# A change to a kernel

A Trainium2 kernel in raw Bass. Each change is traced through the code before it is run; then its result is given, and at the end why.

## The inputs

From the reference program:

~~~python
kernel_name = 'mk_macaron_d1_jaxref_r8_1e8380'
~~~

The reference program's inputs, by name, type and shape:

~~~text
L0_attn_x: float32 [32, 256, 128]
L0_attn_in_w1: float32 [512, 128]
L0_attn_conv_w1: float32 [256, 1, 4]
L0_attn_conv_b1: float32 [256]
L0_attn_xp_w1: float32 [40, 256]
L0_attn_dtp_w1: float32 [256, 8]
L0_attn_dtp_b1: float32 [256]
L0_attn_A_log1: float32 [256, 16]
L0_attn_Dvec1: float32 [256]
L0_attn_out_w1: float32 [128, 256]
L0_attn_in_w2: float32 [512, 128]
L0_attn_conv_w2: float32 [256, 1, 4]
L0_attn_conv_b2: float32 [256]
L0_attn_xp_w2: float32 [40, 256]
L0_attn_dtp_w2: float32 [256, 8]
L0_attn_dtp_b2: float32 [256]
L0_attn_A_log2: float32 [256, 16]
L0_attn_Dvec2: float32 [256]
L0_attn_out_w2: float32 [128, 256]
L0_ffn_gate_w: float32 [8, 128]
L0_ffn_wg: float32 [8, 512, 128]
L0_ffn_wu: float32 [8, 512, 128]
L0_ffn_wd: float32 [8, 128, 512]
~~~

## The kernel

This version passes the check below. Parts that the changes do not touch are left out, as marked.

~~~python
from contextlib import ExitStack
import concourse.bass as bass
from concourse import mybir
F32 = mybir.dt.float32
F32R = mybir.dt.float32r
I32 = mybir.dt.int32
U32 = mybir.dt.uint32
ALU = mybir.AluOpType
ACT = mybir.ActivationFunctionType
AX_X = mybir.AxisListType.X
P = 128
DMA = 16
EPS = 1e-5
DVE_PRE = [f"{s}{r}" for r in (0, 1) for s in ("lo", "delta")]
ACT_PRE = [f"{s}{r}" for r in (0, 1) for s in (
    "xc0_", "xc1_", "z0_", "z1_", "hi", "relu0_", "abs0_", "relu1_", "abs1_", "exp", "ln")]
PE_PRE = [f"{s}{r}" for r in (0, 1) for s in (
    "conv0_", "conv1_", "z0_", "z1_", "xdbl", "dt0_", "dt1_")]
DVE_NORM = ["stats", "aggr", "shift"]
# ... lines 20 to 26 stand in the diff
POOL_UNITS = (5, 8, 11, 14)
MUL_LEAD, SPREAD_LEAD, FETCH_C, FETCH_B, DECAY_LEAD, SUM_LAG = 3, 2, 3, 5, 3, 2
# ... lines 29 to 38 left out
def wait(eng, sem, value):
    if isinstance(value, int) and value <= 0:
        return
    eng.wait_ge(sem, value)
def macaron_kernel(nc, x, gateT, wgT, wuT, wdT, inT, xpT, dtpT, chan, outT, ident, tri, e_rank,
                   e_reset, tile_rank, dest, pad, out):
    T, D = x.shape
    L = 256
    NT = T // P
    NP = T // (2 * L)
    E = gateT.shape[1]
    I = wgT.shape[1] // E
    IC = I // P
# ... lines 52 to 59 left out
    S = 2
    W = S * L
    G = 4
    NG = NT // G
    HT = 2
    TP = HT * P
    TILES = -(-(2 * T + E * (TP - 1)) // TP)
# ... lines 67 to 74 stand in the diff
        def sb(name, shape, dt=F32):
            return ctx.enter_context(nc.sbuf_tensor(name, shape, dt))
        def sem(name):
            return ctx.enter_context(nc.semaphore(name))
        X = sb("X", [P, NT, D])
        wgu = sb("wgu", [P, 2 * E * I])
        wg_sb, wu_sb = wgu[:, 0:E * I], wgu[:, E * I:2 * E * I]
        wd_sb = sb("wd_sb", [P, E * IC, D])
# ... lines 83 to 91 left out
        id_sb = sb("id_sb", [P, P])
        tri_sb = sb("tri_sb", [P, P])
# ... lines 94 to 104 stand in the diff
        MV = sb("MV", [P, G, 2])
        shift = sb("shift", [P, G])
        xn4 = sb("xn4", [P, G, D])
        st = sb("st", [P, G, 6])
# ... lines 109 to 112 left out
        wt = sb("wt", [P, 2, NT])
        rank_sb = sb("rank_sb", [P, E])
        er_sb = sb("er_sb", [P, E * NT])
        tn_sb = sb("tn_sb", [1, TILES])
        I1 = sb("I1", [P, 2, NT])
# ... lines 118 to 124 stand in the diff
        CW = C * W
        BUF = R * (3 * CW + W) + 3 * CW
        buf = sb("buf", [P, BUF])
        PARTS = 2 * TP + 2 * TP + 4 * I + 4 * I
        with nc.sbuf_tensor("parts", [P, PARTS], F32R) as parts:
            pass
        over = sb("over", [P, (R + 1) * CW])
# ... lines 132 to 138 stand in the diff
        w_lo = parts[:, 4 * TP + 4 * I:].rearrange("p (b w) -> p b w", w=2 * I)
        wd_e = carve(1040, 4 * IC * D).rearrange("p (b w) -> p b w", w=IC * D)
# ... lines 141 to 149 stand in the diff
        CS = carve(13360, E * NT)
        ST = carve(13872, NT * 6).rearrange("p (t k) -> p t k", k=6)
# ... lines 152 to 159 stand in the diff
        Cs = carve(2 * R * CW, R * W).rearrange("p (b w) -> p b w", b=R)
        rest = R * (2 * CW + W)
        prod = carve(rest, 2 * CW).rearrange("p (b w) -> p b w", b=2)
        Bs = carve(rest + 2 * CW, 2 * W).rearrange("p (b w) -> p b w", b=2)
        tmp = over[:, R * CW:(R + 1) * CW]
        xnT = carve(rest + 3 * CW, 2 * W).rearrange("p (b s t) -> p b s t", b=2, s=S)
# ... lines 166 to 175 left out
        pairs = [ctx.enter_context(nc.psum_tensor(f"bank{2 * i}_{2 * i + 1}", [P, 1024], F32)) for i in range(4)]
# ... lines 177 to 200 stand in the diff
                             (rank_sb[:, :], e_rank), (er_sb[:, :], e_reset), (tn_sb[:, :], tile_rank),
                             (dest_sb[:, :, :], dest)]:
                sp.dma_start(dst, src).then_inc(s["loaded_s"], DMA)
            for j in range(4):
# ... lines 205 to 212 stand in the diff
                             (dtp_sb[BC:BC + RK, :, :], dtpT.rearrange("r k n -> k r n")),
                             (dtp_sb[LOW + BC:, :, :], dtpT.rearrange("r k n -> k r n")),
# ... lines 215 to 242 stand in the diff
                sp.wait_ge(s["pair_added"], 2 * p)
                sp.sem_inc(s["fetch_turn"], 1)
                sp.dma_start(y_pair[:, :, :, :], y_rows(p)).then_inc(s["y_pair_in"], DMA)
            def store_rows(u, r):
                sp.wait_ge(s["bc_copied"], u + 1)
                sp.dma_start(rows[r, :, :], bc_out[:, :]).then_inc(s["bc_stored"], DMA)
            def fetch_C(u, r, n):
                if n == 0:
                    sp.wait_ge(s["bc_stored"], (u + 1) * DMA)
                    sp.sem_inc(s["fetch_turn"], 1)
                wait(sp, s["hC_ready"], u * NS + n + 1 - R)
                sp.dma_start(Cs[:, n % R, :], rows[r, NS + n:NS + n + 1, :].broadcast_to([P, W])
                             ).then_inc(s[f"C_in{n % R}"], DMA)
            def fetch_B(u, r, n):
                j = POOL_UNITS.index(n)
                wait(sp, s["pool_mul_done"], pool_before(u, n) - 1)
# ... lines 259 to 279 left out
            for p in range(1, NP - 1):
                pair_rows(p, False)
            pair_rows(NP - 1, True)
# ... lines 283 to 289 stand in the diff
                    if g >= 4:
                        sp.wait_ge(s["comb_done"], g - 3)
                    sp.dma_start(y_in[:, g % 4, :, :, :], y_rows(g)).then_inc(s[f"y_in{g % 4}"], DMA)
                if g >= 3:
                    h = g - 3
                    sp.wait_ge(s["comb_done"], h + 1)
                    sp.dma_start(out[h * G * P:(h + 1) * G * P, :].rearrange("(t p) d -> p t d", p=P),
                                 X[:, h * G:(h + 1) * G, :]).then_inc(s["stored"], DMA)
            sp.wait_ge(s["stored"], NG * DMA)
        @block.gpsimd
        def _(pool):
# ... lines 301 to 340 stand in the diff
                pool.sem_inc(s["rstd_turn"], 1)
                pool.tensor_scalar(ve[:, 0:G], MV[:, :, 1], EPS, None, ALU.add).then_inc(s["vareps_pre"], 1)
                pool.wait_ge(s["vareps_pre"], p + 1)
                pool.tensor_tensor(rs[:, 0:G], ve[:, 0:G], half[:, 0:G], ALU.pow).then_inc(s["rstd_pre"], 1)
            def product(p, r, n):
                u = p * 2 + r
                j = POOL_UNITS.index(n)
                turn = pool_before(u, n)
# ... lines 349 to 351 left out
                else:
                    wait(pool, s["scan_done1"], (u - 1) * NS + POOL_UNITS[j - 2] + 1)
# ... lines 354 to 358 left out
            def times_C(p, r, n):
# ... lines 360 to 365 left out
                pool.tensor_tensor(hC[:, b, :].rearrange("p (c w) -> p c w", c=C),
                                   hs[:, b, :].rearrange("p (c w) -> p c w", c=C),
                                   Cs[:, b, :].unsqueeze(1).broadcast_to([P, C, W]),
                                   ALU.mult).then_inc(s["hC_ready"], 1)
            def pair(p, first, last):
                for r in range(2):
                    for n in range(NS):
# ... lines 373 to 381 left out
                                rstd(p + 1)
# ... lines 383 to 389 stand in the diff
                pool.tensor_tensor(xt, xt, y_pair[:, :, k, :], ALU.add).then_inc(s["pair_added"], 1)
            def size_times_input(p, r):
                pool.wait_ge(s["dve_pre"], done(DVE_PRE, f"delta{r}", p))
                pool.tensor_tensor(du[r], delta[r], xc[r], ALU.mult).then_inc(s["du_done"], 1)
# ... lines 394 to 403 left out
        def _(dve):
            V = nc.vector
            seq = [0]
            def chain(ins, name="route_dve", count=0):
                if name == "route_dve":
                    seq[0] += 1
                    count = seq[0]
                ins.then_inc(s[name], 1)
                dve.wait_ge(s[name], count)
            dve.wait_ge(s["loaded_s"], 7 * DMA)
# ... lines 414 to 419 stand in the diff
                        ins = V.bn_stats(ST[:, bass.ds(g * G + t, 1), :], X[:, bass.ds(g * G + t, 1), :])
                    ins.then_inc(s["stats_done"], 1)
# ... lines 422 to 428 stand in the diff
                    chain(V.tensor_tensor(mean[:, q], ST[:, q, 1], ST[:, q, 4], ALU.add))
                    chain(V.tensor_tensor(ve[:, q], ST[:, q, 1], ST[:, q, 4], ALU.subtract))
                    chain(V.tensor_scalar(mean[:, q], mean[:, q], 0.5, None, ALU.mult))
                    chain(V.scalar_tensor_tensor(out=ve[:, q], in0=ve[:, q], scalar=0.25, in1=ve[:, q],
# ... lines 433 to 436 left out
                    V.tensor_scalar(ve[:, q], ve[:, q], EPS, None, ALU.add).then_inc(s["vareps_done"], 1)
                def normalise(g, rows):
                    for t in range(G):
                        ins = V.tensor_scalar(rows[:, t:t + 1, :], X[:, bass.ds(g * G + t, 1), :],
# ... lines 441 to 449 stand in the diff
                        moments(j + 1)
                    if m == 1 and j == 0:
# ... lines 452 to 466 stand in the diff
                    one = O12[:, k, :, :]
                    chain(V.tensor_reduce(best[:, k, :], LG[:, :, :], AX_X, ALU.max))
                    chain(V.tensor_tensor(one, LGe, best[:, k, :].unsqueeze(1).broadcast_to([P, E, NT]),
                                          ALU.is_equal))
# ... lines 471 to 479 left out
                dve.wait_ge(s["route_act"], m + 1)
# ... lines 481 to 484 left out
                dve.wait_ge(s["route_pe"], 2 * m + 2)
# ... lines 486 to 494 left out
                chain(V.tensor_tensor(CS[:, :], CS[:, :], tot, ALU.subtract))
                chain(V.tensor_tensor(CS[:, :], CS[:, :], bank[6][:, 0:E * NT], ALU.add))
                chain(V.tensor_tensor(CS3, CS3, cnt[:, 3, :].unsqueeze(2).broadcast_to([P, E, NT]), ALU.add))
# ... lines 498 to 532 stand in the diff
                    V.tensor_tensor(x_lo[:, b, :], bank[6][:, 0:TP], x_hi[:, b, :].bitcast(F32),
                                    ALU.subtract).then_inc(s["xlo_dve"], 1)
                def expert_of(i):
                    return dve.value_load(te[0:1, bass.ds(i, 1)], min_val=0, max_val=E - 1)
                def low_w(i, q, e):
                    dve.wait_ge(s["whi_act"], m * TILES + i + 1)
                    wait(dve, s["up_pe"], 2 * (m * TILES + i) - 2)
# ... lines 540 to 542 left out
                    wait(dve, s["down_pe"], m * TILES + i - 3)
                    V.tensor_copy(wd_e[:, q, :].rearrange("p (c d) -> p c d", d=D),
                                  wd_sb[:, bass.ds(e * IC, IC), :]).then_inc(s["wlo_dve"], 1)
                def hidden(i, b, h):
                    H = 2 * (m * TILES + i) + h
                    dve.wait_ge(s["silu_act"], H + 1)
                    dve.wait_ge(s["up_pe"], H + 1)
                    wait(dve, s["down_pe"], m * TILES + i - 1)
                    V.tensor_tensor(hid[:, b, h * 2 * TP:(h + 1) * 2 * TP], sg[:, h, :], bank[2 + h][:, :],
                                    ALU.mult).then_inc(s["hid_dve"], 1)
                def four(k):
                    for q in range(4):
                        i = k * 4 + q
                        more = not (isinstance(i, int) and i == TILES - 1)
# ... lines 557 to 563 stand in the diff
                        hidden(i, q % 2, 1)
                dve.wait_ge(s["loaded_w"], (3 + 2 * m) * DMA)
# ... lines 566 to 568 left out
                with dve.Fori(1, TILES // 4 - 1) as k:
# ... lines 570 to 579 stand in the diff
            dve.wait_ge(s["loaded_m"], 6 * DMA)
            for r in range(2):
                for c in range(C):
                    ins = V.tensor_tensor(tap_diag[:, r * C + c, :, :],
# ... lines 584 to 587 left out
            for r in range(2):
                for c in range(C):
                    cols = slice(c * P, (c + 1) * P)
                    ins = V.tensor_tensor(tapW[:, r, :, cols], bank[r * C + c].rearrange("p (j d) -> p j d", j=KW),
# ... lines 592 to 594 left out
            V.tensor_scalar(negA[:, :, :, :], negA[:, :, :, :], -1.0, None, ALU.mult).then_inc(s["negA_done"], 1)
# ... lines 596 to 607 left out
                dve.sem_inc(s["aggr_turn"], 1)
# ... lines 609 to 612 left out
                dve.sem_inc(s["aggr_turn"], 1)
# ... lines 614 to 633 left out
            def gate(u, r):
                dve.wait_ge(s["y_done"], (u + 1) * NS)
                wait(dve, s["pe_post"], u)
                for c in range(C):
                    ins = V.tensor_tensor(gat[:, c * W:(c + 1) * W], bank[4 + c], zs[r][:, c * W:(c + 1) * W], ALU.mult)
# ... lines 639 to 648 left out
            def scan(p, r, n):
# ... lines 650 to 653 left out
                if on_pool(n):
                    turn = pool_before(u, n)
# ... lines 656 to 663 left out
                else:
                    turn = vector_before(u, n)
# ... lines 666 to 709 left out
            dve.wait_ge(s["hC_ready"], 2 * NP * NS)
            dve.wait_ge(s["res_done"], 2 * NP - 1)
            moe(1)
# ... lines 713 to 747 stand in the diff
                def high_x(i, b):
                    act.wait_ge(s["turned_pe"], m * TILES + i + 1)
                    wait(act, s["up_pe"], 2 * (m * TILES + i) - 2)
                    A.activation(x_hi[:, b, :], bank[6][:, 0:TP], ACT.Copy).then_inc(s["xhi_act"], 1)
                def expert_of(i):
                    return act.value_load(te[0:1, bass.ds(i, 1)], min_val=0, max_val=E - 1)
                def high_w(i, b, e):
                    wait(act, s["up_pe"], 2 * (m * TILES + i) - 2)
                    wait(act, s["wlo_dve"], m * TILES + i - 1)
                    for k, w in ((0, wg_sb), (1, wu_sb)):
                        ins = A.activation(w_hi[:, b, k * I:(k + 1) * I], w[:, bass.ds(e * I, I)], ACT.Copy)
                    ins.then_inc(s["whi_act"], 1)
                def silu(i, h):
                    H = 2 * (m * TILES + i) + h
                    act.wait_ge(s["gate_pe"], H + 1)
                    wait(act, s["hid_dve"], H - 1)
                    A.activation(sg[:, h, :], bank[h][:, :], ACT.Silu).then_inc(s["silu_act"], 1)
# ... lines 765 to 775 stand in the diff
                        more = not (isinstance(i, int) and i == TILES - 1)
# ... lines 777 to 784 left out
                act.wait_ge(s["loaded_w"], (3 + 2 * m) * DMA)
# ... lines 786 to 793 left out
            act.wait_ge(s["loaded_m"], 6 * DMA)
            A.activation(negA[:, :, :, :], ch[:, :, :, ALOG:ALOG + NS], ACT.Exp).then_inc(s["expA_done"], 1)
# ... lines 796 to 798 left out
            def normalise(p):
                act.wait_ge(s["dve_norm"], done(DVE_NORM, "shift", p))
                wait(act, s["xt_pre"], p)
                for t in range(G):
# ... lines 803 to 808 stand in the diff
                src = bank[7].rearrange("p (s t) -> p s t", s=S)
                A.activation(xnT[:, 0, :, :], src, ACT.Copy).then_inc(s["act_norm"], 1)
                A.activation(xnT[:, 1, :, ::-1], src, ACT.Copy).then_inc(s["act_norm"], 1)
            def silus(p, r):
# ... lines 813 to 848 left out
            def decay_to_bank(p, r, n):
                for c in range(C):
                    act.wait_ge(s[f"scan_done{c}"], p * 2 * NS + r * NS + n)
                    A.activation(bank[c], delta[r][:, c * W:(c + 1) * W], ACT.Exp,
                                 scale=negA[:, r, c, n:n + 1]).then_inc(s[f"dP_ready{c}"], 1)
            def pair(p, first, last):
                for r in range(2):
                    pv, rv = (p, 1) if r == 0 else (p + 1, 0)
                    prep = not (last and r == 1)
                    for n in range(NS):
# ... lines 859 to 869 left out
                        if n == ACT_AT["hi"]:
                            split_hi(pv, rv)
                        if n == ACT_AT["parts"]:
# ... lines 873 to 889 stand in the diff
            for p in range(1, NP - 1):
                pair(p, False, False)
            pair(NP - 1, False, True)
            act.wait_ge(s["res_done"], 2 * NP)
            moe(1)
        @block.tensor
        def _(pe):
            M = nc.tensor
# ... lines 898 to 935 stand in the diff
                    ins.then_inc(s["turned_pe"], 1)
                def product(bk, b, at):
# ... lines 938 to 943 left out
                def gate(i, b, h):
                    H = 2 * (m * TILES + i) + h
                    if h == 0:
                        pe.wait_ge(s["xlo_dve"], m * TILES + i + 1)
                        pe.wait_ge(s["wlo_dve"], m * TILES + i + 1)
                    wait(pe, s["silu_act"], H - 1)
                    product(bank[h], b, h * 2 * P).then_inc(s["gate_pe"], 1)
# ... lines 951 to 1032 left out
            def spread(p, r, n):
                turn = vector_before(p * 2 + r, n)
# ... lines 1035 to 1109 left out
def kernel(**inputs):
# ... lines 1111 to 1115 left out
    T, D = x.shape[0] * x.shape[1], x.shape[2]
    wg, wu, wd = a["ffn_wg"], a["ffn_wu"], a["ffn_wd"]
    E, I, _ = wg.shape
    NT, IC = T // P, I // P
# ... lines 1120 to 1160 left out
        args.append(nc.dram_tensor(name, v.shape, mybir.dt.from_np(v.dtype), kind="ExternalInput").ap())
# ... lines 1162 to 1165 left out
~~~

## The check

Each version is built for the chip and then run in the instruction-level simulator with its race detector on. The run must end, and the outputs must be finite and agree with the reference within bounds. A version can fail by a data race, a semaphore race, a deadlock, NaN or inf, wrong values, a read of memory that it has not written, or a refusal by the build. The simulator fills memory that was never written with NaN and refuses most reads of bytes that still belong to an earlier tile. The race detector takes semaphore waits and drains, with what follows from them, as order. Queue order serves between TensorE's matmuls and transposes, except in the row-tile case below; on another engine it does not order a compute instruction's write after an earlier compute instruction's read, whatever the distance. It also counts as data races, when nothing orders them, two engines on one PSUM bank and 32-partition quadrant, reads included; two matmuls from different row tiles of one tiling mode into one bank and quadrant; and two Pool instructions in which different Q7 cores both read or both write the same 16 partitions, the cores being counted from each operand's start partition. A wait on an engine's compute instruction covers its earlier compute instructions. Most reads of SBUF or PSUM bytes last written under another tensor's name are refused, padding included.

## Change 1, to the kernel above

~~~diff
--- before.py
+++ after.py
@@ -20,7 +20,7 @@
 ACT_NORM = ["xn", "xnT", "xnTrev"]
 DVE_AT = {"gate": 2, "stats": 5, "lo": 8, "res": 8, "shift": 9, "size": 12}
 POOL_AT = {"first": 0, "second": 1, "rstd": 7, "du": 13}
-ACT_AT = {"silus": 4, "hi": 7, "parts": 10, "ln": 11, "xn": 12, "xnT": 15}
+ACT_AT = {"silus": 4, "hi": 7, "parts": 10, "ln": 11, "xn": 12, "scale": 13, "xnT": 15}
 PE_AT = {"conv": 0, "z": 5, "xdbl": 6, "out": 7, "dt": 9, "xt": 13}
 SP_AT = {"pair": 3, "rows": 9}
 NSTATE = 16
@@ -67,8 +67,7 @@
     TILES = -(-TILES // 4) * 4
     assert D == P and C == 2 and I == 512 and W == 512 and NG == NP and NG % 2 == 0
     CONV, CB, DTB, DSK, ALOG = 0, 4, 5, 6, 7
-    DX = D + 2
-    xs = nc.dram_tensor("slot_rows", [TILES * TP, DX], F32, kind="Internal").ap()
+    xn_rows = nc.dram_tensor("token_rows", [T, D], F32, kind="Internal").ap()
     rows = nc.dram_tensor("state_rows", [2, 2 * NS, W], F32, kind="Internal").ap()
     yt = nc.dram_tensor("token_outputs", [2 * T + 4 * TP, D], F32, kind="Internal").ap()
     with ExitStack() as ctx:
@@ -94,11 +93,11 @@
         ones_sb = sb("ones_sb", [P, P])
         half = sb("half", [P, NT])
         dest_sb = sb("dest_sb", [P, NT, 2])
-        pad_row = sb("pad_row", [P, DX])
+        pad_sb = sb("pad_sb", [P, 1])
+        iota_sb = sb("iota_sb", [P, TILES * HT])
+        slot_out = sb("slot_out", [P, TILES * HT], U32)
+        slot_token = sb("slot_token", [P, TILES * HT], I32)
         y_pair = sb("y_pair", [P, G, 2, D])
-        ids = sb("ids", [P, 4, HT], U32)
-        padding = sb("padding", [P, HT])
-        slot_wt = sb("slot_wt", [P, 4, HT])
         sel = sb("sel", [ROWS, BC], F32R)
         assert 8 * C * W <= 2 * E * I
         unit = [wgu[:, k * C * W:(k + 1) * C * W] for k in range(8)]
@@ -118,7 +117,6 @@
         cnt = sb("cnt", [P, 4, E])
         cnti = sb("cnti", [P, 2, E], I32)
         SLf = sb("SLf", [P, 2, NT])
-        SL = sb("SL", [P, NT, 2], U32)
         tef = sb("tef", [1, TILES])
         te = sb("te", [1, TILES], I32)
         R = 4
@@ -132,7 +130,7 @@
         assert PARTS <= (R + 1) * CW
         def carve(at, n):
             return buf[:, at:at + n]
-        xin = carve(0, 4 * HT * DX).rearrange("p (b h d) -> p b h d", h=HT, d=DX)
+        xin = carve(0, 4 * HT * D).rearrange("p (b h d) -> p b h d", h=HT, d=D)
         x_hi = parts[:, 0:2 * TP].rearrange("p (b d) -> p b d", d=TP)
         x_lo = parts[:, 2 * TP:4 * TP].rearrange("p (b d) -> p b d", d=TP)
         w_hi = parts[:, 4 * TP:4 * TP + 4 * I].rearrange("p (b w) -> p b w", w=2 * I)
@@ -141,9 +139,16 @@
         sg = carve(3088, 2 * 2 * TP).rearrange("p (b w) -> p b w", w=2 * TP)
         hid = carve(4112, 2 * IC * TP).rearrange("p (b w) -> p b w", w=IC * TP)
         yo = carve(6160, 4 * HT * D).rearrange("p (b h d) -> p b h d", h=HT, d=D)
-        rowsA = carve(7184, 4 * G * DX).rearrange("p (b k t d) -> p b k t d", k=2, t=G, d=DX)
+        rowsN = carve(7184, 4 * G * D).rearrange("p (b t d) -> p b t d", t=G, d=D)
         xnTr = carve(9264, 2 * G * P).rearrange("p (b d) -> p b d", d=G * P)
-        rowsN = carve(10288, 2 * G * D).rearrange("p (b t d) -> p b t d", t=G, d=D)
+        COLS, RING_P, RING_C = TILES * HT, 8, 7
+        part_of = carve(10288, 2 * NT).rearrange("p (k t) -> p k t", k=2)
+        col_of = carve(10416, 2 * NT).rearrange("p (k t) -> p k t", k=2)
+        dest1 = carve(10544, 2 * NT).rearrange("p (k t) -> p k t", k=2)
+        pad_out = carve(10672, COLS)
+        empty = carve(10816, COLS)
+        hot_col = carve(3088, RING_C * COLS).rearrange("p (b c) -> p b c", c=COLS)
+        hot_part = carve(4112, RING_P * P).rearrange("p (b c) -> p b c", c=P)
         LG = carve(11312, NT * E).rearrange("p (t e) -> p t e", e=E)
         O12 = carve(11824, 2 * E * NT).rearrange("p (k e t) -> p k e t", k=2, e=E)
         MK = carve(12848, E * NT).rearrange("p (e t) -> p e t", e=E)
@@ -152,8 +157,8 @@
         tc8 = buf[0:1, 14256:14256 + TILES * E].rearrange("p (t e) -> p t e", e=E)
         assert 14256 + TILES * E <= BUF
         y_in = carve(0, 8 * G * D).rearrange("p (b t k d) -> p b t k d", t=G, k=2, d=D)
-        ZEROED = 4 * DMA
-        idx = sb("idx", [P, 2, 2 * G], U32)
+        SLi = carve(10960, 2 * NT).bitcast(I32).rearrange("p (k t) -> p k t", k=2)
+        SLp = carve(11088, 2 * NT).bitcast(I32).rearrange("p (k t) -> p k t", k=2)
         dA = over[:, 0:R * CW].rearrange("p (b c s t) -> p b c s t", b=R, c=C, s=S)
         hs = carve(0, R * CW).rearrange("p (b w) -> p b w", b=R)
         hC = carve(R * CW, R * CW).rearrange("p (b w) -> p b w", b=R)
@@ -177,24 +182,18 @@
         bank = [pairs[i // 2][:, (i % 2) * 512:(i % 2 + 1) * 512] for i in range(8)]
         B_bank = bank[2:4]
         names = """
-            scatter_turn fetch_turn rstd_turn out_turn aggr_turn loaded_x0 loaded_x1 loaded_x2 loaded_x3 loaded_s loaded_m
-            loaded_w zeroed pad_in pad_done y_pair_in y_in0 y_in1 y_in2 y_in3 ids_done consts
+            fetch_turn rstd_turn out_turn aggr_turn loaded_x0 loaded_x1 loaded_x2 loaded_x3 loaded_s loaded_m
+            loaded_w pad_in y_pair_in y_scaled y_in0 y_in1 y_in2 y_in3 consts xn_stored iota_done iota_copied
+            hot_pe hot_p hot_c list_done ids_ready
             stats_done dve_norm act_norm xt_pre vareps_done rstd_done xn_done xt_done xnT_done
-            logit_done logits_act route_dve route_pe route_act stage_done scat0 scat1 xin0 xin1 xin2
-            xin3 st0 st1 st2 st3 turned_pe xhi_act xlo_dve whi_act wlo_dve pad_found gate_pe up_pe
+            logit_done logits_act route_dve route_pe route_act xin0 xin1 xin2
+            xin3 st0 st1 st2 st3 turned_pe xhi_act xlo_dve whi_act wlo_dve gate_pe up_pe
             silu_act hid_dve down_pe yo_act comb_done comb_first stored diff_done mask_done slots_done
             experts_done expA_done pair_added dtp_zeroed diag_ready taps_spread taps_ready skip_ready gated du_done dve_pre
             act_pre pe_pre vareps_pre rstd_pre res_done pe_post negA_done bcB_ready bc_copied bc_stored C_in0 C_in1 C_in2 C_in3 B_in0 B_in1 dA_ready
             dP_ready0 dP_ready1 mul_done pool_mul_done scan_done0 scan_done1 hC_ready y_done""".split()
         s = {n: sem(n) for n in names}
         block = ctx.enter_context(nc.Block())
-        NITER = NG // 2
-        def clear_slots(eng):
-            eng.wait_ge(s["pad_done"], 1)
-            n = TILES * HT // 4
-            for a in range(4):
-                eng.dma_start(xs[a * n * P:(a + 1) * n * P, :].rearrange("(t p) d -> p t d", p=P),
-                              pad_row[:, :].unsqueeze(1).broadcast_to([P, n, DX])).then_inc(s["zeroed"], DMA)
         @block.sync
         def _(sp):
             for dst, src in [(id_sb[:, :], ident), (tri_sb[:, :], tri), (gate_sb[:, :], gateT),
@@ -205,8 +204,12 @@
                 t0, t1 = j * NT // 4, (j + 1) * NT // 4
                 sp.dma_start(X[:, t0:t1, :], x[t0 * P:t1 * P, :].rearrange("(t p) d -> p t d", p=P)
                              ).then_inc(s[f"loaded_x{j}"], DMA)
-            for dst, src in [(wg_sb, wgT), (wu_sb, wuT), (wd_sb[:, :, :], wdT)]:
-                sp.dma_start(dst, src).then_inc(s["loaded_w"], DMA)
+            def store_tokens(m, g):
+                sp.wait_ge(s["xn_done"], m * NG + g + 1)
+                sp.dma_start(xn_rows[g * G * P:(g + 1) * G * P, :].rearrange("(t p) d -> p t d", p=P),
+                             rowsN[:, g % 4, :, :]).then_inc(s["xn_stored"], DMA)
+            for g in range(NG):
+                store_tokens(0, g)
             sp.wait_ge(s["dtp_zeroed"], 1)
             for dst, src in [(in_sb[:, :, :], inT.rearrange("r p n -> p r n")),
                              (xp_sb[:, :, :, :], xpT.rearrange("r p c n -> p r c n")),
@@ -215,28 +218,11 @@
                              (ch[:, :, :, :], chan.rearrange("r p c n -> p r c n")),
                              (out_sb[:, :, :, :], outT.rearrange("r p c n -> p r c n"))]:
                 sp.dma_start(dst, src).then_inc(s["loaded_m"], DMA)
-            def load_slots(m, i, b):
-                wait(sp, s["turned_pe"], m * TILES + i - 3)
-                wait(sp, s["ids_done"], m * TILES + i - 3)
-                sp.dma_start(xin[:, b, :, :], xs[bass.ds(i * TP, TP), :].rearrange("(h p) d -> p h d", h=HT)
-                             ).then_inc(s[f"xin{b}"], DMA)
-            def experts(m):
-                sp.wait_ge(s["scat0"], (m + 1) * NG // 2 * 2 * G * DMA)
-                sp.wait_ge(s["scat1"], (m + 1) * NG // 2 * 2 * G * DMA)
-                for i in range(4):
-                    load_slots(m, i, i)
-                with sp.Fori(1, TILES // 4) as k:
-                    for b in range(4):
-                        load_slots(m, k * 4 + b, b)
             def outputs_there(m):
                 for b in range(4):
                     sp.wait_ge(s[f"st{b}"], (m + 1) * TILES // 4 * HT * DMA)
             def y_rows(g):
                 return yt[bass.ds(g * (2 * G * P), 2 * G * P), :].rearrange("(t p k) d -> p t k d", p=P, k=2)
-            experts(0)
-            for b in range(4):
-                sp.wait_ge(s[f"xin{b}"], TILES // 4 * DMA)
-            clear_slots(sp)
             outputs_there(0)
             sp.dma_start(y_pair[:, :, :, :], y_rows(0)).then_inc(s["y_pair_in"], DMA)
             def load_pair(p):
@@ -283,7 +269,8 @@
             sp.wait_ge(s["gated"], 2 * NP)
             sp.dma_start(wg_sb, wgT).then_inc(s["loaded_w"], DMA)
             sp.dma_start(wu_sb, wuT).then_inc(s["loaded_w"], DMA)
-            experts(1)
+            for g in range(NG):
+                store_tokens(1, g)
             outputs_there(1)
             for g in range(NG + 3):
                 if g < NG:
@@ -301,40 +288,42 @@
             pool.memset(ones_sb[:, :], 1.0).then_inc(s["consts"], 1)
             pool.memset(half[:, :], -0.5).then_inc(s["consts"], 1)
             pool.memset(dtp_sb[:, :, :], 0.0).then_inc(s["dtp_zeroed"], 1)
-            pool.memset(pad_row[:, 0:D], 0.0).then_inc(s["consts"], 1)
-            pool.memset(pad_row[:, D + 1:DX], 0.0).then_inc(s["consts"], 1)
-            pool.dma_start(pad_row[:, D:D + 1], pad).then_inc(s["pad_in"], DMA)
-            pool.wait_ge(s["consts"], 4)
-            pool.wait_ge(s["pad_in"], DMA)
-            pool.sem_inc(s["pad_done"], 1)
+            pool.dma_start(pad_sb[:, :], pad).then_inc(s["pad_in"], DMA)
             def moe(m):
                 for j in range(4):
                     cols = slice(j * NT // 4, (j + 1) * NT // 4)
                     pool.wait_ge(s["vareps_done"], m * 4 + j + 1)
                     pool.tensor_tensor(rs[:, cols], ve[:, cols], half[:, cols], ALU.pow).then_inc(s["rstd_done"], 1)
-                pool.wait_ge(s["zeroed"], (m + 1) * ZEROED)
-                def scatter(g, b):
-                    pool.wait_ge(s["stage_done"], m * NG + g + 1)
-                    pool.sem_inc(s["scatter_turn"], 1)
-                    for t in range(G):
-                        for k in range(2):
-                            pool.indirect_dma_start(
-                                out=xs[:, :], out_offset=bass.IndirectOffsetOnAxis(
-                                    ap=idx[:, b, 2 * t + k:2 * t + k + 1], axis=0),
-                                in_=rowsA[:, b, k, t, :], in_offset=None).then_inc(s[f"scat{b}"], DMA)
-                with pool.Fori(0, NITER) as i:
-                    for b in range(2):
-                        scatter(i * 2 + b, b)
-                def put_outputs(k, q):
-                    pool.wait_ge(s["yo_act"], m * TILES + k * 4 + q + 1)
+                pool.wait_ge(s["iota_copied"], 1)
+                pool.wait_ge(s["slots_done"], m + 1)
+                for j in range(2 * NT):
+                    wait(pool, s["hot_pe"], m * 2 * NT + j - RING_P + 1)
+                    pool.tensor_scalar(hot_part[:, j % RING_P, :], iota_sb[:, 0:P], part_of[:, j % 2, j // 2:j // 2 + 1],
+                                       None, ALU.is_equal).then_inc(s["hot_p"], 1)
+                def get_tokens(i):
+                    wait(pool, s["turned_pe"], m * TILES + i - 3)
                     pool.sem_inc(s["out_turn"], 1)
                     for h in range(HT):
                         pool.indirect_dma_start(
-                            out=yt[:, :], out_offset=bass.IndirectOffsetOnAxis(ap=ids[:, q, h:h + 1], axis=0),
-                            in_=yo[:, q, h, :], in_offset=None).then_inc(s[f"st{q}"], DMA)
-                with pool.Fori(0, TILES // 4) as k:
-                    for q in range(4):
-                        put_outputs(k, q)
+                            out=xin[:, i % 4, h, :], out_offset=None, in_=xn_rows[:, :],
+                            in_offset=bass.IndirectOffsetOnAxis(ap=slot_token[:, i * HT + h:i * HT + h + 1], axis=0)
+                        ).then_inc(s[f"xin{i % 4}"], DMA)
+                def put_outputs(i):
+                    pool.wait_ge(s["yo_act"], m * TILES + i + 1)
+                    pool.sem_inc(s["out_turn"], 1)
+                    for h in range(HT):
+                        pool.indirect_dma_start(
+                            out=yt[:, :], out_offset=bass.IndirectOffsetOnAxis(
+                                ap=slot_out[:, i * HT + h:i * HT + h + 1], axis=0),
+                            in_=yo[:, i % 4, h, :], in_offset=None).then_inc(s[f"st{i % 4}"], DMA)
+                pool.wait_ge(s["xn_stored"], (m + 1) * NG * DMA)
+                pool.wait_ge(s["ids_ready"], m + 1)
+                for i in range(4):
+                    get_tokens(i)
+                for i in range(TILES):
+                    if i + 4 < TILES:
+                        get_tokens(i + 4)
+                    put_outputs(i)
             moe(0)
             def rstd(p):
                 pool.wait_ge(s["dve_norm"], done(DVE_NORM, "aggr", p))
@@ -383,7 +372,7 @@
                         if n == POOL_AT["du"] and not (last and r == 1):
                             size_times_input(p + r, 1 - r)
             def combine(p, k):
-                pool.wait_ge(s["y_pair_in"], (p + 1) * DMA)
+                pool.wait_ge(s["y_scaled"], p + 1)
                 wait(pool, s["pair_added"], 2 * p + k)
                 pool.sem_inc(s["out_turn"], 1)
                 xt = X[:, bass.ds(p * G, G), :]
@@ -414,6 +403,7 @@
             dve.wait_ge(s["consts"], 2)
             V.tensor_copy(sel[0:LOW, :], id_sb[0:LOW, 0:BC])
             chain(V.tensor_copy(sel[LOW:ROWS, :], id_sb[LOW:ROWS, LOW:LOW + BC]))
+            iota = bank[5][:, 0:COLS]
             def moe(m):
                 def stats(g):
                     for t in range(G):
@@ -422,7 +412,7 @@
                 def moments(j):
                     if m == 0:
                         dve.wait_ge(s[f"loaded_x{j}"], DMA)
-                    with dve.Fori(j * NG // 4, (j + 1) * NG // 4) as g:
+                    for g in range(j * NG // 4, (j + 1) * NG // 4):
                         stats(g)
                     dve.wait_ge(s["stats_done"], m * NG + (j + 1) * NG // 4)
                     q = slice(j * NT // 4, (j + 1) * NT // 4)
@@ -441,9 +431,10 @@
                                               mean[:, bass.ds(g * G + t, 1)], rs[:, bass.ds(g * G + t, 1)],
                                               ALU.subtract, ALU.mult)
                     return ins
-                def normalise_for_logits(g, b):
-                    wait(dve, s["xt_done"], m * NG + g - 1)
-                    normalise(g, rowsN[:, b, :, :]).then_inc(s["xn_done"], 1)
+                def normalise_for_logits(g):
+                    wait(dve, s["xt_done"], m * NG + g - 3)
+                    wait(dve, s["xn_stored"], (m * NG + g - 3) * DMA)
+                    normalise(g, rowsN[:, g % 4, :, :]).then_inc(s["xn_done"], 1)
                 moments(0)
                 for j in range(4):
                     if j < 3:
@@ -452,15 +443,18 @@
                         post_residual(2 * NP - 1, NP - 1, 1)
                         dve.wait_ge(s["res_done"], 2 * NP)
                     dve.wait_ge(s["rstd_done"], m * 4 + j + 1)
-                    lo, hi = j * NITER // 4, (j + 1) * NITER // 4
-                    if j == 0:
-                        for b in range(2):
-                            normalise_for_logits(b, b)
-                        lo = 1
-                    if lo < hi:
-                        with dve.Fori(lo, hi) as i:
-                            for b in range(2):
-                                normalise_for_logits(i * 2 + b, b)
+                    for g in range(j * NG // 4, (j + 1) * NG // 4):
+                        normalise_for_logits(g)
+                dve.wait_ge(s["iota_done"], m + 1)
+                if m == 0:
+                    V.tensor_copy(iota_sb[:, :], iota).then_inc(s["iota_copied"], 1)
+                chain(V.tensor_copy(slot_token[:, :], iota))
+                chain(V.tensor_scalar(slot_token[:, :], slot_token[:, :], 7, None, ALU.bitwise_and))
+                chain(V.tensor_copy(pad_out, slot_token[:, :]))
+                dve.wait_ge(s["pad_in"], DMA)
+                chain(V.tensor_scalar(pad_out, pad_out, float(P), pad_sb[:, 0:1], ALU.mult, ALU.add))
+                chain(V.tensor_scalar(pad_out, pad_out, 1.0, None, ALU.add))
+                chain(V.tensor_scalar(dest1, dest_sb[:, :, :].rearrange("p t k -> p k t"), 1.0, None, ALU.add))
                 dve.wait_ge(s["logits_act"], (m + 1) * NG)
                 LGe = LG[:, :, :].rearrange("p t e -> p e t")
                 for k in range(2):
@@ -498,35 +492,28 @@
                 for k in range(2):
                     chain(V.tensor_tensor(O12[:, k, :, :], O12[:, k, :, :], CS3, ALU.mult))
                     chain(V.tensor_reduce(SLf[:, k, :], O12[:, k, :, :].rearrange("p e t -> p t e"), AX_X, ALU.add))
-                chain(V.tensor_copy(SL[:, :, :], SLf[:, :, :].rearrange("p k t -> p t k")), "slots_done", m + 1)
+                chain(V.tensor_copy(SLi[:, :, :], SLf[:, :, :]))
+                chain(V.tensor_scalar(SLp[:, :, :], SLi[:, :, :], P - 1, None, ALU.bitwise_and))
+                chain(V.tensor_copy(part_of, SLp[:, :, :]), "slots_done", m + 1)
+                chain(V.tensor_scalar(SLp[:, :, :], SLi[:, :, :], P.bit_length() - 1, None, ALU.logical_shift_right))
+                chain(V.tensor_copy(col_of, SLp[:, :, :]))
+                for j in range(2 * NT):
+                    at = (slice(None), j % 2, slice(j // 2, j // 2 + 1))
+                    wait(dve, s["hot_pe"], m * 2 * NT + j - RING_C + 1)
+                    V.tensor_scalar(hot_col[:, j % RING_C, :], iota, col_of[at], dest1[at],
+                                    ALU.is_equal, ALU.mult).then_inc(s["hot_c"], 1)
                 chain(V.tensor_tensor(tc8[:, :, :], tn_sb[:, :].unsqueeze(2).broadcast_to([1, TILES, E]),
                                       cnt[0:1, 1, :].unsqueeze(1).broadcast_to([1, TILES, E]), ALU.is_ge))
                 chain(V.tensor_reduce(tef[:, :], tc8[:, :, :], AX_X, ALU.add))
                 chain(V.tensor_scalar(te[:, :], tef[:, :], float(E - 1), None, ALU.min), "experts_done", m + 1)
-                def stage(g, b, k):
-                    wait(dve, s[f"scat{b}"], (m * NITER + k) * 2 * G * DMA)
-                    for k in range(2):
-                        normalise(g, rowsA[:, b, k, :, 0:D])
-                    V.tensor_copy(rowsA[:, b, :, :, D], dest_sb[:, bass.ds(g * G, G), :].rearrange("p t k -> p k t"))
-                    V.tensor_copy(rowsA[:, b, :, :, D + 1], wt[:, :, bass.ds(g * G, G)])
-                    V.tensor_copy(idx[:, b, :], SL[:, bass.ds(g * G, G), :].rearrange("p t k -> p (t k)")
-                                  ).then_inc(s["stage_done"], 1)
-                for b in range(2):
-                    stage(b, b, 0)
-                with dve.Fori(1, NITER) as i:
-                    for b in range(2):
-                        stage(i * 2 + b, b, i)
-                def slot_columns(i, q, k):
-                    dve.wait_ge(s[f"xin{q}"], (m * (TILES // 4) + k + 1) * DMA)
-                    wait(dve, s[f"st{q}"], (m * (TILES // 4) + k) * HT * DMA)
-                    V.tensor_copy(slot_wt[:, q, :], xin[:, q, :, D + 1])
-                    wait(dve, s["ids_done"], m * TILES + i)
-                    for h in range(HT):
-                        ins = V.tensor_scalar(padding[:, h:h + 1], xin[:, q, h, D:D + 1], float(2 * T),
-                                              float((q * HT + h) * P), ALU.is_ge, ALU.mult)
-                    ins.then_inc(s["pad_found"], 1)
-                    dve.wait_ge(s["pad_found"], m * TILES + i + 1)
-                    V.tensor_tensor(ids[:, q, :], xin[:, q, :, D], padding[:, :], ALU.add).then_inc(s["ids_done"], 1)
+                slots = bank[4][:, 0:COLS]
+                dve.wait_ge(s["hot_pe"], (m + 1) * 2 * NT)
+                V.tensor_scalar(slot_token[:, :], slots, 1.0, -1.0, ALU.max, ALU.add)
+                chain(V.tensor_scalar(empty, slots, 0.5, None, ALU.is_lt))
+                V.tensor_scalar(slot_token[:, :], slot_token[:, :], 1, None, ALU.logical_shift_right)
+                chain(V.tensor_tensor(empty, empty, pad_out, ALU.mult))
+                chain(V.scalar_tensor_tensor(out=slot_out[:, :], in0=slots, scalar=-1.0, in1=empty,
+                                             op0=ALU.add, op1=ALU.add), "ids_ready", m + 1)
                 def low_x(i, b):
                     dve.wait_ge(s["xhi_act"], m * TILES + i + 1)
                     wait(dve, s["up_pe"], 2 * (m * TILES + i) - 2)
@@ -557,7 +544,6 @@
                         if more:
                             e = expert_of(i + 1)
                             low_x(i + 1, (q + 1) % 2)
-                        slot_columns(i, q, k)
                         if more:
                             low_w(i + 1, (q + 1) % 4, e)
                         hidden(i, q % 2, 0)
@@ -570,10 +556,12 @@
                     four(k)
                 four(TILES // 4 - 1)
             def combine(g, rows):
-                xt = X[:, bass.ds(g * G, G), :]
                 for k in range(2):
-                    V.tensor_tensor(xt, xt, rows[:, :, k, :], ALU.add).then_inc(
-                        s["comb_done" if k else "comb_first"], 1)
+                    for t in range(G):
+                        xt = X[:, bass.ds(g * G + t, 1), :].rearrange("p t d -> p (t d)")
+                        ins = V.scalar_tensor_tensor(out=xt, in0=rows[:, t, k, :], scalar=wt[:, k, bass.ds(g * G + t, 1)],
+                                                     in1=xt, op0=ALU.mult, op1=ALU.add)
+                    ins.then_inc(s["comb_done" if k else "comb_first"], 1)
                     if k == 0:
                         dve.wait_ge(s["comb_first"], g + 1)
             moe(0)
@@ -713,35 +701,30 @@
             def combine_group(g, b, k):
                 dve.wait_ge(s[f"y_in{b}"], (k + 1) * DMA)
                 combine(g, y_in[:, b, :, :, :])
-            with dve.Fori(0, NG // 4) as k:
-                for b in range(4):
-                    combine_group(k * 4 + b, b, k)
+            for g in range(NG):
+                combine_group(g, g % 4, g // 4)
             dve.wait_ge(s["comb_done"], NG)
         @block.scalar
         def _(act):
             A = nc.scalar
             def moe(m):
-                def evacuate(g, b):
+                def evacuate(g):
                     act.wait_ge(s["xt_done"], m * NG + g + 1)
                     wait(act, s["logit_done"], m * NG + g - 1)
-                    A.activation(xnTr[:, b, :], bank[b][:, :], ACT.Copy).then_inc(s["xnT_done"], 1)
-                def copy_logits(g, b):
+                    A.activation(xnTr[:, g % 2, :], bank[g % 2], ACT.Copy).then_inc(s["xnT_done"], 1)
+                def copy_logits(g):
                     act.wait_ge(s["logit_done"], m * NG + g + 1)
-                    A.activation(LG[:, bass.ds(g * G, G), :], bank[4 + b][:, 0:G * E].rearrange("p (t e) -> p t e", e=E),
+                    A.activation(LG[:, g * G:(g + 1) * G, :],
+                                 bank[4 + g % 2][:, 0:G * E].rearrange("p (t e) -> p t e", e=E),
                                  ACT.Copy).then_inc(s["logits_act"], 1)
-                evacuate(0, 0)
+                evacuate(0)
                 if m == 0:
-                    clear_slots(act)
-                for b in range(2):
-                    evacuate(b + 1, 1 - b)
-                    copy_logits(b, b)
-                with act.Fori(1, NITER - 1) as i:
-                    for b in range(2):
-                        evacuate(i * 2 + b + 1, 1 - b)
-                        copy_logits(i * 2 + b, b)
-                evacuate(NG - 1, 1)
-                copy_logits(NG - 2, 0)
-                copy_logits(NG - 1, 1)
+                    for dst, src in [(wg_sb, wgT), (wu_sb, wuT), (wd_sb[:, :, :], wdT)]:
+                        act.dma_start(dst, src).then_inc(s["loaded_w"], DMA)
+                for g in range(NG):
+                    if g + 1 < NG:
+                        evacuate(g + 1)
+                    copy_logits(g)
                 act.wait_ge(s["diff_done"], m + 1)
                 A.activation(SLf[:, 1, :], SLf[:, 0, :], ACT.Exp).then_inc(s["route_act"], 1)
                 act.wait_ge(s["experts_done"], m + 1)
@@ -765,11 +748,8 @@
                 def copy_out(i, q, k):
                     act.wait_ge(s["down_pe"], m * TILES + i + 1)
                     wait(act, s[f"st{q}"], (m * (TILES // 4) + k) * HT * DMA)
-                    act.wait_ge(s["ids_done"], m * TILES + i + 1)
-                    for h in range(HT):
-                        ins = A.activation(yo[:, q, h, :], bank[7][:, h * D:(h + 1) * D], ACT.Copy,
-                                           scale=slot_wt[:, q, h:h + 1])
-                    ins.then_inc(s["yo_act"], 1)
+                    A.activation(yo[:, q, :, :], bank[7][:, 0:HT * D].rearrange("p (h d) -> p h d", h=HT),
+                                 ACT.Copy).then_inc(s["yo_act"], 1)
                 def four(k):
                     for q in range(4):
                         i = k * 4 + q
@@ -803,6 +783,13 @@
                     ins = A.activation(xn4[:, t, :], X[:, bass.ds(p * G + t, 1), :].rearrange("p t d -> p (t d)"),
                                        ACT.Identity, bias=shift[:, t:t + 1], scale=rs[:, t:t + 1])
                 ins.then_inc(s["act_norm"], 1)
+            def scale_outputs(p):
+                act.wait_ge(s["y_pair_in"], (p + 1) * DMA)
+                for t in range(G):
+                    for k in range(2):
+                        ins = A.activation(y_pair[:, t, k, :], y_pair[:, t, k, :], ACT.Copy,
+                                           scale=wt[:, k, p * G + t:p * G + t + 1])
+                ins.then_inc(s["y_scaled"], 1)
             def normT(p):
                 act.wait_ge(s["xt_pre"], p + 1)
                 wait(act, s["pe_pre"], done(PE_PRE, "z1_1", p - 1))
@@ -873,17 +860,21 @@
                             softplus_parts(pv, rv)
                         if n == ACT_AT["ln"]:
                             log1pexp(pv, rv)
+                        if r == 1 and n == ACT_AT["scale"] and p + 2 < NP:
+                            scale_outputs(p + 2)
                         if r == 0 and not last:
                             if n == ACT_AT["xn"]:
                                 normalise(p + 1)
                             if n == ACT_AT["xnT"]:
                                 normT(p + 1)
+            scale_outputs(0)
             normalise(0)
             normT(0)
             silus(0, 0)
             split_hi(0, 0)
             softplus_parts(0, 0)
             log1pexp(0, 0)
+            scale_outputs(1)
             for n in range(DECAY_LEAD):
                 decay(0, 0, n)
             pair(0, True, False)
@@ -898,38 +889,42 @@
             pe.wait_ge(s["loaded_s"], 7 * DMA)
             pe.wait_ge(s["consts"], 2)
             def moe(m):
-                def turn(g, b):
+                def turn(g):
                     pe.wait_ge(s["xn_done"], m * NG + g + 1)
                     wait(pe, s["xnT_done"], m * NG + g - 1)
                     for t in range(G):
-                        ins = M.transpose(bank[b][:, t * P:(t + 1) * P], rowsN[:, b, t, :], id_sb[:, :])
+                        ins = M.transpose(bank[g % 2][:, t * P:(t + 1) * P], rowsN[:, g % 4, t, :], id_sb[:, :])
                     ins.then_inc(s["xt_done"], 1)
-                def logits(g, b):
+                def logits(g):
                     pe.wait_ge(s["xnT_done"], m * NG + g + 1)
                     wait(pe, s["logits_act"], m * NG + g - 1)
                     for t in range(G):
-                        ins = M.matmul(bank[4 + b][:, t * E:(t + 1) * E], xnTr[:, b, t * P:(t + 1) * P],
+                        ins = M.matmul(bank[4 + g % 2][:, t * E:(t + 1) * E], xnTr[:, g % 2, t * P:(t + 1) * P],
                                        gate_sb[:, :], start=True, stop=True)
                     ins.then_inc(s["logit_done"], 1)
-                turn(0, 0)
-                for b in range(2):
-                    turn(b + 1, 1 - b)
-                    logits(b, b)
-                with pe.Fori(1, NITER - 1) as i:
-                    for b in range(2):
-                        turn(i * 2 + b + 1, 1 - b)
-                        logits(i * 2 + b, b)
-                turn(NG - 1, 1)
-                logits(NG - 2, 0)
-                logits(NG - 1, 1)
+                turn(0)
+                for g in range(NG):
+                    if g + 1 < NG:
+                        turn(g + 1)
+                    logits(g)
+                pe.wait_ge(s["logits_act"], (m + 1) * NG)
+                M.matmul(bank[5][:, 0:P], ones_sb[:, :], tri_sb[:, :], start=True, stop=True)
+                M.matmul(bank[5][:, P:COLS], ones_sb[:, :], tri_sb[:, 0:COLS - P], start=True, stop=False)
+                M.matmul(bank[5][:, P:COLS], ones_sb[:, :], ones_sb[:, 0:COLS - P], start=False,
+                         stop=True).then_inc(s["iota_done"], 1)
                 pe.wait_ge(s["mask_done"], m + 1)
                 flat = MK[:, :, :].rearrange("p e t -> p (e t)")
                 M.matmul(bank[6][:, 0:E * NT], tri_sb[:, :], flat, start=True, stop=True).then_inc(s["route_pe"], 1)
                 M.matmul(bank[7][:, 0:E * NT], ones_sb[:, :], flat, start=True, stop=True).then_inc(s["route_pe"], 1)
+                for j in range(2 * NT):
+                    pe.wait_ge(s["hot_p"], m * 2 * NT + j + 1)
+                    pe.wait_ge(s["hot_c"], m * 2 * NT + j + 1)
+                    M.matmul(bank[4][:, 0:COLS], hot_part[:, j % RING_P, :], hot_col[:, j % RING_C, :],
+                             start=(j == 0), stop=(j == 2 * NT - 1)).then_inc(s["hot_pe"], 1)
                 pe.wait_ge(s["experts_done"], m + 1)
                 pe.wait_ge(s["loaded_w"], (3 + 2 * m) * DMA)
                 def turn_slots(i, q, k):
-                    pe.wait_ge(s[f"xin{q}"], (m * (TILES // 4) + k + 1) * DMA)
+                    pe.wait_ge(s[f"xin{q}"], (m * (TILES // 4) + k + 1) * HT * DMA)
                     wait(pe, s["xlo_dve"], m * TILES + i)
                     for h in range(HT):
                         ins = M.transpose(bank[6][:, h * P:(h + 1) * P], xin[:, q, h, 0:D], id_sb[:, :])
~~~

### Trace

1. The hunks in order.
- ACT_AT gains "scale": 13. `xs` becomes DRAM `xn_rows` [T, D].
- `pad_row`, `ids`, `padding`, `slot_wt`, `SL` and `idx` go; `pad_sb`, `iota_sb`, `slot_out` and `slot_token` come.
- Carves: `xin` narrows to D, `rowsN` moves to 7184 with four slots; `part_of`, `col_of`, `dest1`, `pad_out`, `empty`, `hot_col`, `hot_part`, `SLi` and `SLp` are new.
- Semaphores: `xn_stored`, `iota_*`, `hot_*`, `ids_ready` and `y_scaled` are new; `zeroed`, `scat*`, `ids_done` and `stage_done` go.
- SP: `store_tokens` replaces slot loads and clearing; weight loads move to the ACT queue.
- Pool: builds `hot_part`, gathers tokens into `xin`, scatters outputs; `combine` waits on `y_scaled`.
- DVE: four-slot normalise, one-hot columns, slot lists, weighted final `combine`.
- ACT: unscaled `copy_out`, new `scale_outputs`.
- PE: iota in bank 5, slot list in bank 4, `xin` counts times HT.

2. Sizes. The carve spacing gives 2·NT = 128, so NT = 64, T = 8192, NG = 16, and E = 8 from `LG` (512). TILES = ceil((16384 + 2040)/256) = 72, COLS = 144. `rowsN` spans 7184..9232, below `xnTr` at 9264..10288. Then `part_of`..10416, `col_of`..10544, `dest1`..10672, `pad_out`..10816, `empty`..10960, `SLi`..11088, `SLp`..11216, below `LG` at 11312. `hot_col` ends at 4096, `hot_part` at 5136, `xin` at 1024. No live carves overlap. All are one tensor `buf`, so names agree.

3. Is the iota right? `ones_sb` against `tri_sb` gives column sums, c for a strict prefix matrix, as the rank product on `flat` implies. Columns 128..143: a start=True matmul, then start=False adding 128. The Trainium skill says `first_mm` clears bits, not data, over the bank, so columns 0..127 survive and the third matmul accumulates. `copy_logits` reads of bank 5 are finished: `pe.wait_ge(s["logits_act"], (m + 1) * NG)`. Closed.

4. Is the slot list right? Slot = col·128 + part; the matmul sums hot_part[token, part]·(dest+1) over 128 `j`. Unique slots give dest+1, empty ones 0. `slot_token` = (max(v,1)−1)>>1 is the token, since `y_rows` has row token·2+k. `slot_out` = v−1 + empty·(pad + (c&7)·128 + 1), the old padding formula, as q·HT+h = c mod 8. The chained `empty` instruction waits past the earlier `slot_token` write before the shift. Values are finite and consistent.

5. Rings for the one-hots. DVE at j = 7 waits `hot_pe` ≥ 1, Pool at j = 8 waits ≥ 1, each the matmul that read the reused slot; at j = 127 the waits are 121 and 120. For m = 1 the base is 128. PE waits both `hot_p` and `hot_c`. `part_of` reaches Pool through `slots_done`, `iota_sb` through `iota_copied`. Later `sg` and `hid` writes follow PE results issued after the hot matmuls. Closed.

6. Gather and outputs. `get_tokens(4)` waits `turned_pe` ≥ 1. PE waits xin (18m + k + 1)·32, and the next pair of DMAs for that slot comes only after the turn, so the count is unambiguous. The first gather waits `xn_stored` ≥ 256, all sixteen stores. The old index lists are read by DMAs whose `st` completions SP collects before the next pass. Closed.

7. `scale_outputs(p + 2)` waits `y_pair_in` (p+3)·16. SP's `load_pair` waits `pair_added` 2p, so only one such load is in flight. ACT's in-place result reaches `combine` through `y_scaled`. The exact SP and Pool placement is left out; POOL_AT 0/1, SP_AT 3 and ACT 13 in the later half fit the preloads of 0 and 1. No cycle is shown.

8. Final `combine`: sixteen row operations, the last of each k raising one semaphore; k = 1 waits `comb_first` ≥ g+1, covering earlier ones. `wt` is [P,1] per token column, a legal scalar operand. Closed.

9. `rowsN` reuse. SP runs `for g in range(NG): store_tokens(0, g)`, each `sp.wait_ge(s["xn_done"], m * NG + g + 1)` followed by a DMA adding 16 to the single `xn_stored`. Does anything make store g+1 wait for store g to finish? No: SP waits only on `xn_done`. DVE can fill groups 0..3 without any `xn_stored` wait (g−3 ≤ 0), so stores 0, 1, 2 and 3 may all be in flight.

10. At g = 4 DVE executes `wait(dve, s["xn_stored"], (m * NG + g - 3) * DMA)`, a wait for 16, meaning that store 0 has finished reading slot 0. The sixteen may instead come from store 1 or from parts of several stores. The Trainium skill on DMA states that completion is not FIFO per issuing engine, and that two in-flight DMAs sharing a semaphore can fill each other's count. `xt_done` ≥ 1 covers PE's read only, not the DMA's. At g = 10 the wait is 112 with stores 6..9 possibly open; at g = 15 it is 192 with 11..14 open.

11. Could the passing code's pattern show this to be accepted? Its shared waits differ: `loaded_s` and `loaded_m` wait for full totals, `loaded_x0..3`, `y_in0..3`, `C_in0..3` and `st0..3` are split by slot, and `y_pair_in` is serialised. The printed kernel has no other partial wait over overlapping DMAs. The question stays open into a failure: a wait that different increments can meet, with slot 0 overwritten under a reading DMA as its consequence.

12. Other places: the weight DMAs are waited at 48 and later 80, with the second batch issued much later; SBUF growth is about 141 words per partition; integer operations use int32 in and out on DVE. At m = 1, `rowsN` covers old `hC` and `Cs` bytes, and `hC_ready` and `res_done` precede it.

13. Weighing: the arithmetic, rings and bank use hold. The `xn_stored` waits from g = 4 of the first pass are ambiguous whatever the timing, and come before the routing. The forecast is a semaphore race there; a data race on `rowsN` is the same fault in its second guise.

Verdict before the run: it fails with a semaphore race (chance of passing: 14 in 100).

### Result

The version failed with a semaphore race.

~~~text
SemaphoreRace: DVE (I-7433) waits for semaphore $119 xn_stored >= 16, which can be met by SP (I-64) (incremented it to 16) and also by SP (I-70) (incremented it to 64): on hardware the wait may pass after either.
~~~

## Trying a fix

Steps 9 and 10 found this fault: DVE's `xn_stored >= 16` at g = 4 can be met by SP's I-64 or by I-70, which the message counts up to 64, the total of four stores. The repair tried here gives each `rowsN` slot its own count.

~~~diff
--- before.py
+++ after.py
@@ -184,5 +184,6 @@
         names = """
             fetch_turn rstd_turn out_turn aggr_turn loaded_x0 loaded_x1 loaded_x2 loaded_x3 loaded_s loaded_m
-            loaded_w pad_in y_pair_in y_scaled y_in0 y_in1 y_in2 y_in3 consts xn_stored iota_done iota_copied
+            loaded_w pad_in y_pair_in y_scaled y_in0 y_in1 y_in2 y_in3 consts iota_done iota_copied
+            xn_stored0 xn_stored1 xn_stored2 xn_stored3
             hot_pe hot_p hot_c list_done ids_ready
             stats_done dve_norm act_norm xt_pre vareps_done rstd_done xn_done xt_done xnT_done
@@ -208,5 +209,5 @@
                 sp.wait_ge(s["xn_done"], m * NG + g + 1)
                 sp.dma_start(xn_rows[g * G * P:(g + 1) * G * P, :].rearrange("(t p) d -> p t d", p=P),
-                             rowsN[:, g % 4, :, :]).then_inc(s["xn_stored"], DMA)
+                             rowsN[:, g % 4, :, :]).then_inc(s[f"xn_stored{g % 4}"], DMA)
             for g in range(NG):
                 store_tokens(0, g)
@@ -317,5 +318,6 @@
                                 ap=slot_out[:, i * HT + h:i * HT + h + 1], axis=0),
                             in_=yo[:, i % 4, h, :], in_offset=None).then_inc(s[f"st{i % 4}"], DMA)
-                pool.wait_ge(s["xn_stored"], (m + 1) * NG * DMA)
+                for b in range(4):
+                    pool.wait_ge(s[f"xn_stored{b}"], (m + 1) * (NG // 4) * DMA)
                 pool.wait_ge(s["ids_ready"], m + 1)
                 for i in range(4):
@@ -434,5 +436,5 @@
                 def normalise_for_logits(g):
                     wait(dve, s["xt_done"], m * NG + g - 3)
-                    wait(dve, s["xn_stored"], (m * NG + g - 3) * DMA)
+                    wait(dve, s[f"xn_stored{g % 4}"], (m * (NG // 4) + g // 4) * DMA)
                     normalise(g, rowsN[:, g % 4, :, :]).then_inc(s["xn_done"], 1)
                 moments(0)
~~~

Store g + 4 is issued only after `xn_done` of group g + 4, which DVE raises after waiting for store g, so each semaphore has one DMA open. With NG = 16 each slot gets four stores a pass: Pool waits for 64, then 128, and the second pass opens at 64. Three more semaphores are needed. The main risk is a second fault behind this one, in the placement of `scale_outputs` against left-out SP and Pool lines. Chance of passing: 77 in 100.

The patched version passed the check.

The run confirms the per-slot counts and shows no second fault behind them. It was in the simulator; the patched version was not run on a chip. The patch cures the fault and gives up neither the four-slot overlap nor any part of the change, at the price of three more semaphores. The risk named for `scale_outputs` did not show. The printed lines show no other place to mend.

## Why change 1 failed

The deciding rule is in the Trainium skill's page on DMA: completion is not FIFO per issuing engine, and two DMAs in flight that share one semaphore can fill each other's count. Before the change no DMA read `rowsN`; PE alone did, under `xt_done`. The scatters from `rowsA` had `scat0` and `scat1`, each waited for in full. A chip could be harmed too: DVE could overwrite slot 0 while store 0 still reads it, leaving wrong token rows. That was not run.

The trace in hindsight. The forecast was right. Step 10 decided it, with step 9 supplying the four unguarded stores.

Step 11 holds for the printed lines. DVE waits `dve.wait_ge(s["loaded_w"], (3 + 2 * m) * DMA)`, which is the full total of three at m = 0 and five at m = 1; the waits on `loaded_s` for `7 * DMA` cover a list of seven, three entries in the diff and four in the lines after it.

Step 8 is false in its count: the final `combine` issues eight row operations per group, four for each k, not sixteen. Its conclusion does not depend on the number. Step 6 is right about `slot_out` only where it says that the index lists are read by DMAs that complete on `st`: `slot_token` is read by the gathers, which raise `xin0` to `xin3`, and PE waits for those counts before each turn. Its conclusion stands.

Step 7 rested on left-out placement of the pair loads. The patched version keeps the iota, one-hot, gather and scaling code and passes, which supports the conclusions of steps 3 to 8 for the simulator only.

To carry over. When a change stores a ring of buffers by DMA and reuses a slot after a partial count, look for a store on the same semaphore that the wait does not count. If its increment is ordered neither after the wait nor after the increments that the wait counts, the count does not show that the store reading the slot is done. Several stores in flight that are all counted by the wait do no harm.
